# A change to a kernel

A Trainium2 kernel in raw Bass. Each change is traced through the code before it is run; then its result is given, and at the end why.

## The inputs

From the reference program:

~~~python
kernel_name = 'mk_gps_d1_gnn_r8_508ab7'
~~~

The reference program's inputs, by name, type and shape:

~~~text
x: float32 [1250, 1024]
src: int32 [20000]
dst: int32 [20000]
L0_gnn_W: float32 [1024, 1024]
L0_gnn_b: float32 [1024]
L0_mix_Wq: float32 [1024, 1024]
L0_mix_bq: float32 [1024]
L0_mix_Wk: float32 [1024, 1024]
L0_mix_bk: float32 [1024]
L0_mix_Wv: float32 [1024, 1024]
L0_mix_bv: float32 [1024]
L0_mix_Wo: float32 [1024, 1024]
L0_mix_bo: float32 [1024]
L0_mix_orf: float32 [256, 64]
L0_ffn_gate_w: float32 [8, 1024]
L0_ffn_gate_b: float32 [8]
L0_ffn_expert_w: float32 [8, 1024, 1024]
L0_ffn_expert_b: float32 [8, 1024]
~~~

## The kernel

This version passes the check below. Parts that the changes do not touch are left out, as marked.

~~~python
from contextlib import ExitStack
import concourse.bass as bass
from concourse import mybir
P = 128
N, D = 1250, 1024
TT = -(-N // P)
NP = TT * P
LAST = N - (TT - 1) * P
KT = D // P
CW = 512
NC = D // CW
H, DK, M = 16, 64, 256
MH = M // P
# ... lines 14 to 16 left out
PAIRS = -(-EDGES // PAIR) + 1
MAXT = (2 * N + 2 * (P - 1)) // P + 1 + 2 * (E - 2) + 1
FAR = 4096
# ... lines 20 to 26 stand in the diff
EPS_PHI = 1e-6
QW = 256
NQ = D // QW
# ... lines 30 to 35 left out
START = 5
PHI_SCALE = float(DK) ** -0.25
SQ_SCALE = (1.0 / (2.0 * DK ** 0.5) / PHI_SCALE) ** 0.5
# ... lines 39 to 47 left out
ds = bass.ds
def gps_layer(nc, x, dst_pairs, src_cols, dst_cols, wg, bg, wq, bq, wk, bk, wv, bv, wo, bo, orf,
              gate_w, gate_b, expert_w, expert_b, out):
    x2n_half = [nc.dram_tensor(f"x2n_half{c}", [NP, CW], F32, kind="Internal").ap() for c in range(NC)]
    h_half = nc.dram_tensor("h_half", [TT, P, CW], F32, kind="Internal").ap()
    rests = nc.dram_tensor("count_rests", [TT + 1, P, NP], F32R, kind="Internal").ap()
    y1 = nc.dram_tensor("y1_scratch", [NC, TT, P, CW], F32, kind="Internal").ap()
    ctx = ExitStack()
    with ctx:
        def sem(name):
            return ctx.enter_context(nc.semaphore(name))
        def keep(name, shape, dt, where=ctx):
            return where.enter_context(nc.sbuf_tensor(name, shape, dt))
# ... lines 61 to 69 stand in the diff
        deg = keep("deg", [P, TT], F32)
        biasT = keep("biasT", [P, 3, KT], F32)
        PB = ctx.enter_context(nc.psum_tensor("PB", [P, 8 * 512], F32))
        s0 = ExitStack()
        s1 = ExitStack()
        hrf = keep("hrf", [P, 2, TT, QW], F32, s1)
        s1.close()
        hr = keep("hr", [P, 2, TT, QW], F32R, s0)
        s1 = ExitStack()
        wqh0 = keep("wqh0", [P, KT, QW], F32R, s1)
        wql0 = keep("wql0", [P, KT, QW], F32R, s1)
        iota = keep("iota", [P, NP], F16, s1)
        sc = keep("sc", [P, 2 * PAIRS], F32, s1)
        dc = keep("dc", [P, 2 * PAIRS], F32, s1)
        s1.close()
        hh = keep("hh", [P, 2, TT, QW], F32R, s0)
        s0.close()
# ... lines 87 to 90 left out
        attnT = keep("attnT", [P, KT, NP], F32, s0)
        s0.close()
        s0 = ExitStack()
        xg = keep("xg", [P, NC, CW], F32, s0)
        s1 = ExitStack()
        mwh1 = keep("mwh1", [P, KT, D], F32R, s1)
        s1.close()
        s1 = ExitStack()
# ... lines 99 to 102 left out
        s1.close()
        s0.close()
        slot0 = keep("slot0", [P, D * TT], F32)
        pa = ExitStack()
        xh = keep("xh", [P, KT, NP], F32R, pa)
        xl = keep("xl", [P, KT, NP], F32R, pa)
# ... lines 109 to 118 stand in the diff
        pb.close()
        pb = ExitStack()
        sci = keep("sci", [P, 2 * PAIRS], I32, pb)
# ... lines 122 to 134 left out
        pb.close()
        pb = ExitStack()
        ATf = keep("ATf", [P, TT, NP], F32, pb)
        pb.close()
        AT = keep("AT", [P, TT, NP], F32R, pa)
# ... lines 140 to 142 left out
        pb = ExitStack()
        wqh1 = keep("wqh1", [P, KT, QW], F32R, pb)
        wql1 = keep("wql1", [P, KT, QW], F32R, pb)
        ohs = keep("ohs", [P, 4, NP], BF16, pb)
# ... lines 147 to 149 left out
        degacc = keep("degacc", [P, NP], F32, pb)
        dscr = keep("dscr", [P, P], F32, pb)
        rngi = keep("rngi", [1, 4, TT], I32, pb)
        spill = keep("spill", [P, 2, QW], F32, pb)
        lsum = keep("lsum", [P, TT], F32, pb)
# ... lines 155 to 160 stand in the diff
        keep("hw_first", [P, 2, 2, KT, P], F32, pb)
        xrow = keep("xrow", [P, RING, QW], F32, pb)
        resty = keep("resty", [P, QW], F32, pb)
        pb.close()
        hw = keep("hw", [P, 3, 2, KT, P], F32R, pa)
        pb = ExitStack()
        bob = keep("bob", [P, D], F32, pb)
# ... lines 168 to 176 stand in the diff
        pa.close()
        last_raw = ohs[:, 0:2, :].rearrange("p a n -> p (a n)").bitcast(F32)
# ... lines 179 to 184 left out
        pa.close()
        x2 = keep("x2", [P, TT, D], F32)
        pr = ExitStack()
# ... lines 188 to 252 left out
        def bank(b, n=CW):
            return PB[:, 512 * b:512 * b + n]
# ... lines 255 to 298 left out
        class Rows:
            def __init__(self, name, chunks):
# ... lines 301 to 303 left out
                self.wready = sem(f"{name}_wready")
# ... lines 305 to 308 left out
        ro = Rows("ro", NC)
# ... lines 310 to 320 left out
        a_cst = sem("a_cst")
# ... lines 322 to 330 left out
        exp_done = sem("exp_done")
        kph_ready = sem("kph_ready")
        qph_ready = sem("qph_ready")
        kv_done = sem("kv_done")
        kv_evac = sem("kv_evac")
# ... lines 336 to 341 stand in the diff
        s_xhat = sem("s_xhat")
        x2t_done = sem("x2t_done")
# ... lines 344 to 374 left out
        def apart(eng):
            eng.sem_inc(s_apart, 1)
# ... lines 377 to 394 left out
        def graph_over(eng):
            eng.wait_ge(g_free, TILES)
            for i in range(RING):
                eng.wait_ge(g_out[i], stored(i, TILES))
        def rest_tiles(eng):
            eng.wait_ge(rest_count, 1)
            return eng.value_load(fixi[0:1, 0:1], min_val=1, max_val=TT * TT)
# ... lines 402 to 404 left out
        def block_of(i):
            return nc.s_assert_within(i, 0, TT - 1, skip_runtime_bounds_check_because="n is below TT * TT, and 205 / 2048 is a tenth for it")
# ... lines 407 to 413 stand in the diff
            sp.dma_start(sci[:, :], src_cols).then_inc(s_edges[1], 16)
            sp.dma_start(dci[:, :], dst_cols).then_inc(s_edges[2], 16)
# ... lines 416 to 424 left out
            for i in range(SPILL, TILES):
                q, t = i // TT, i % TT
                if i == DEG_AT:
                    sp.wait_ge(at_done, TT)
                    sp.dma_start(bg0, bg[:, 0:CW].rearrange("a (s n) -> a s n", n=QW).broadcast_to([P, 2, QW])).then_inc(s_bias[3], 16)
                sp.wait_ge(tile_evac, i + 1)
                sp.dma_start(h_half[t, :, (q % 2) * QW:(q % 2 + 1) * QW], spill[:, i % 2, :]).then_inc(h_stored[i % 2], 16)
            def load_weights(r, w, c):
                for k in range(KT):
                    i = KT * c + k
                    if i >= 4:
                        sp.wait_ge(r.wready, i - 3)
# ... lines 437 to 449 left out
            sp.dma_start(bob[:, :], bo.broadcast_to([P, D])).then_inc(s_bias[4], 16)
# ... lines 451 to 456 left out
            sp.dma_start(bg1[:, :, :], bg[:, CW:D].rearrange("a (s n) -> a s n", n=QW).broadcast_to([P, 2, QW])).then_inc(s_bias[3], 16)
            sp.dma_start(hraw[:, :, :], wk[0]).then_inc(a_raw, 16)
            for u in range(TILES):
# ... lines 460 to 466 left out
                if u == TT + 4:
                    sp.wait_ge(a_w, START + 1)
                    sp.dma_start(hraw[:, :, :], wv[0]).then_inc(a_raw, 16)
            sp.wait_ge(g_done, TILES)
            sp.dma_start(qf[:, 0:M], orf).then_inc(a_orf, 16)
            sp.wait_ge(a_w, START + 2)
            sp.dma_start(hraw[:, :, :], wq[0]).then_inc(a_raw, 16)
            with sp.Fori(1, KT) as j:
                for i, w in enumerate((wk, wv, wq)):
                    sp.wait_ge(a_w, START + 3 * j + i)
                    sp.dma_start(hraw[:, :, :], w[ds(j, 1)].rearrange("a p k n -> (a p) k n")).then_inc(a_raw, 16)
# ... lines 478 to 482 left out
            sp.dma_start(gb[:, :], gate_b.broadcast_to([P, E])).then_inc(s_bias[6], 16)
# ... lines 484 to 486 left out
            with sp.Fori(1, TT // 2) as g:
                for i in range(2):
                    sp.wait_ge(ro.free, 2 * g + 1 + i)
                    sp.dma_start(yrow[:, i, :], y1[0, ds(2 * g + i, 1)].rearrange("a p n -> (a p) n")).then_inc(o_y[i], 16)
# ... lines 491 to 496 left out
            def load_bias(e):
                sp.dma_start(ebb[:, :], expert_b[ds(e, 1)].broadcast_to([P, D])).then_inc(eb_ready, 16)
# ... lines 499 to 553 left out
        def _(pool):
# ... lines 555 to 589 left out
            for t in range(TT):
                pool.wait_ge(ln_a, 3 * t + 3)
                g.tensor_scalar(varx[:, t:t + 1], ssq[:, t:t + 1], 1.0 / D, EPS_LN, ALU.mult, ALU.add).then_inc(s_rstd, 1)
# ... lines 593 to 595 left out
                g.tensor_scalar(xn_tile(t), xn_tile(t), negmean[:, t:t + 1], rstd[:, t:t + 1], ALU.add,
                                ALU.mult).then_inc(s_xn, 1)
            def low_quarter(q):
                for k in range(KT):
                    i = KT * q + k
                    pool.wait_ge(w_high, i + 1)
                    g.tensor_tensor(wql[q % 2][:, k, :], raw_g[:, i % 4, :], wqh[q % 2][:, k, :].bitcast(F32),
                                    ALU.subtract).then_inc(w_ready, 1)
            def degrees(b):
                pool.wait_ge(at_evac, b + 3)
                pool.wait_ge(s_pchain, b + 1)
                g.tensor_tensor(degacc[:, :], degacc[:, :], counts(b), ALU.add).then_inc(s_pchain, 1)
                pool.wait_ge(s_pchain, b + 2)
                g.tensor_tensor(counts(b).bitcast(F32R), counts(b), AT[:, b, :].bitcast(F32), ALU.subtract).then_inc(rest_made, 1)
# ... lines 610 to 626 left out
            def split_head(j, i):
# ... lines 628 to 632 left out
                g.tensor_tensor(hw[:, i, 1], hraw[:, :, :], hw[:, i, 0].bitcast(F32), ALU.subtract).then_inc(a_w, 1)
            rest_pool = rest_tiles(pool)
            def load_rest(b, t):
                g.dma_start(restb[:, :], rests[ds(b, 1), :, ds(t * P, P)].rearrange("a p n -> (a p) n")).then_inc(rest_ready, 16)
# ... lines 637 to 639 left out
            def add_rests(q):
                with pool.Fori(0, rest_pool) as n:
                    b, t = rest_tile(n)
                    k = rest_pool * q + n
                    pool.wait_ge(rest_taken, k + START + 1)
# ... lines 645 to 647 left out
                    g.dma_start(y1[q // 2, ds(t, 1), :, (q % 2) * QW:(q % 2 + 1) * QW].rearrange("a p n -> (a p) n"), resty[:, :],
                                accum_op=ALU.add).then_inc(rest_added, 16)
# ... lines 650 to 654 left out
            for u in range(TILES):
# ... lines 656 to 659 left out
                g.tensor_tensor(xrow[:, u % RING, :], xrow[:, u % RING, :], bob[:, q * QW:(q + 1) * QW], ALU.add).then_inc(xb_ready, 1)
# ... lines 661 to 668 left out
            def split_slab(r, c, k):
# ... lines 670 to 672 left out
                g.tensor_tensor(wl[c][:, k, :], raw[:, k % 4, :], wh[c][:, k, :].bitcast(F32), ALU.subtract).then_inc(r.wready, 1)
            graph_over(pool)
            g.memset(orfn[:, :, :].bitcast(F32), -1.0).then_inc(a_cst, 1)
            g.memset(vt[:, :, :, DK:DK + 1], 1.0).then_inc(a_cst, 1)
            g.memset(tk[:, :, N:NP].bitcast(F32), 0.0).then_inc(a_cst, 1)
# ... lines 678 to 684 stand in the diff
            g.tensor_tensor(orfn[0:64, 0], qf[0:64, 0:M], orfh[0:64, :].bitcast(F32), ALU.subtract).then_inc(a_cst, 1)
            g.tensor_tensor(orfn[64:128, 1], qf[64:128, 0:M], orfh[64:128, :].bitcast(F32), ALU.subtract).then_inc(a_cst, 1)
            pool.wait_ge(a_cst, 10)
            split_head(0, 2)
# ... lines 689 to 699 stand in the diff
            g.iota(thr[:, :, :], [[0, E], [P, TT]], base=P, channel_multiplier=0,
                   allow_small_or_imprecise_dtypes=True).then_inc(s_route_const, 1)
# ... lines 702 to 716 left out
            def low(k):
                pool.wait_ge(mw_high, k + 1)
                g.tensor_tensor(mwl0[:, k, :], mraw[0][:, k, :], mwh0[:, k, :].bitcast(F32),
                                ALU.subtract).then_inc(mw_ready, 1)
            for t in range(TT):
                pool.wait_ge(s_mean, t + 1)
                g.tensor_scalar(varx[:, t:t + 1], aggr[:, t, 1:2], EPS_LN, None, ALU.add).then_inc(s_rstd2, 1)
# ... lines 724 to 727 left out
            def gather_half(T, c):
                pool.wait_ge(mt_trans, START + 2 * T - 1 + c if c else START + 2 * T - 1)
                apart(pool)
                g.tensor_copy(here[:, c:c + 1], slots[:, ds(T, 1)]).then_inc(here_ready, 1)
# ... lines 732 to 742 left out
            def aim(T):
                apart(pool)
                g.tensor_copy(there[:, :], target[:, ds(T, 1)]).then_inc(there_ready, 1)
            def add_tile(T):
# ... lines 747 to 750 left out
                g.indirect_dma_start(out[:, :], bass.IndirectOffsetOnAxis(ap=there[:, 0:1], axis=0),
                                     ybuf[:, :, :].rearrange("p c n -> p (c n)"), None, bounds_check=N - 1,
                                     oob_is_err=False, compute_op=ALU.add).then_inc(y_added, 16)
# ... lines 754 to 774 left out
        def _(act):
            a = nc.scalar
            for b in range(TT):
                act.wait_ge(s_x[b], 16)
                act.wait_ge(ln_a, 3 * b)
                a.activation(junk, xn_tile(b), ACT.Identity, accum_out=sums[:, b:b + 1]).then_inc(ln_a, 1)
                act.wait_ge(ln_a, 3 * b + 1)
                a.mul(negmean[:, b:b + 1], sums[:, b:b + 1], -1.0 / D).then_inc(ln_a, 1)
# ... lines 783 to 792 left out
            def rest_squares(b):
                act.wait_ge(rest_made, b + 1)
                a.activation(PB[:, 1536 * (b % 2):1536 * (b % 2) + NP], counts(b), ACT.Square, accum_out=lsum[:, b:b + 1]).then_inc(rest_sum, 1)
# ... lines 796 to 818 left out
            for i in range(TILES):
# ... lines 820 to 830 left out
                if i < SPILL:
                    to = hrf[:, q, t, :]
                else:
                    to = spill[:, i % 2, :]
                    if i >= SPILL + 2:
                        act.wait_ge(h_stored[i % 2], 16 * ((i - SPILL) // 2))
                a.activation(to, bank(7 - i % 2, QW), ACT.Copy).then_inc(tile_evac, 1)
# ... lines 838 to 852 left out
            act.wait_ge(a_cst, 10)
            act.wait_ge(s_bias[0], 48)
            act.wait_ge(xt_low, 2 * TT)
            def project(j, i, wi):
                c0, n = THIRDS[i % 3]
                act.wait_ge(proj_done, 6 + 9 * j + 3 * wi + i % 3 + 1)
                act.wait_ge(t_done, START + 6 * j + i)
                act.wait_ge(sq_ready, START + 6 * j + i)
                apart(act)
                a.activation(qf[:, 0:n], bank(i % 3, n), ACT.Identity,
                             bias=biasT[:, wi, ds(j, 1)]).then_inc(qf_ready, 1)
                act.wait_ge(qf_ready, 3 + 6 * j + i + 1)
                act.wait_ge(phi_done, START + 22 * j + KEYS_OVER[i])
                a.activation(tk[0:64, 0, c0:c0 + n], qf[0:64, 0:n], ACT.Copy)
                a.activation(tk[64:128, 1, c0:c0 + n], qf[64:128, 0:n], ACT.Copy).then_inc(t_hi, 1)
                one, two = squares[i % 2]
                act.wait_ge(s_done, START + 6 * j + i)
                a.activation(one[64:96, 0:n], qf[0:32, 0:n], ACT.Square, scale=SQ_SCALE)
                a.activation(two[64:96, 0:n], qf[32:64, 0:n], ACT.Square, scale=SQ_SCALE)
                a.activation(one[0:32, 0:n], qf[64:96, 0:n], ACT.Square, scale=SQ_SCALE)
                a.activation(two[0:32, 0:n], qf[96:128, 0:n], ACT.Square, scale=SQ_SCALE).then_inc(sq_ready, 1)
# ... lines 874 to 887 stand in the diff
                             bias=biasT[:, 1, ds(j, 1)]).then_inc(vt_ready, 1)
            def high_slab(k):
                act.wait_ge(ro.raw[k % 4], ro.before + 16 * (k // 4 + 1))
                a.activation(wh0[:, k, :], raw[:, k % 4, :], ACT.Copy).then_inc(ro.whigh, 1)
# ... lines 892 to 901 stand in the diff
                values(j, 1)
            def pair(j, last):
# ... lines 904 to 915 left out
                if not last:
# ... lines 917 to 922 left out
                if last:
                    for k in range(4, KT):
                        high_slab(k)
                    a.activation(sth[:, 0, 0:KT - 1], attnT[:, 0:KT - 1, 0:P], ACT.Copy).then_inc(first_high, 1)
# ... lines 927 to 949 left out
            for t in range(TT):
                if t < TT - 2:
                    act.wait_ge(ro.done, TT + t + 1)
# ... lines 953 to 963 left out
            a.activation(gd[:, 1, :], gd[:, 0, :], ACT.Exp).then_inc(s_ge, 1)
            def prepare(T, h):
                act.wait_ge(mt_trans, START + 2 * T + h + 1)
# ... lines 967 to 970 left out
            def scale_bias(T, e):
# ... lines 972 to 975 left out
                a.mul(ebg[:, :], ebb[:, :], gate[:, ds(T, 1)]).then_inc(bias_scaled, 1)
# ... lines 977 to 994 left out
        def _(dve):
# ... lines 996 to 1076 left out
            def take_rests(q):
                with dve.Fori(0, rest_dve) as n:
# ... lines 1079 to 1081 left out
                    dve.wait_ge(rest_over, k + START)
                    v.tensor_scalar(resty[:, :], bank(3, QW), dis[:, ds(at, 1)], None, ALU.mult).then_inc(rest_taken, 1)
            for u in range(TILES):
# ... lines 1085 to 1089 left out
                v.scalar_tensor_tensor(out=xrow[:, u % RING, :], in0=bank(4 + u % 4, QW), scalar=dis[:, t:t + 1],
                                       in1=xrow[:, u % RING, :], op0=ALU.mult, op1=ALU.add).then_inc(g_free, 1)
                for b in range(TT):
                    if q in (1, 2) and t == 2 + b * 7 // TT:
# ... lines 1094 to 1096 left out
                        v.tensor_tensor(hrf[:, q - 1, b, :], hrf[:, q - 1, b, :], bg1[:, q - 1, :], ALU.add).then_inc(h_bias, 1)
                        low_scaled(q + 1, b)
            take_rests(NQ - 1)
            def lows(r, src, T, p, at):
                dve.wait_ge(r.high, T + 1)
                v.tensor_tensor(stl[:, p], src[:, :, at], sth[:, p].bitcast(F32), ALU.subtract).then_inc(r.low, 1)
# ... lines 1103 to 1115 left out
            dve.wait_ge(a_cst, 10)
            def stack_lows(j, i):
                c0, n = THIRDS[i % 3]
                dve.wait_ge(qf_ready, 3 + 6 * j + i + 1)
                dve.wait_ge(phi_done, START + 22 * j + KEYS_OVER[i])
# ... lines 1121 to 1124 left out
                v.tensor_tensor(tk[0:64, 1, c0:c0 + n], qf[64:128, 0:n], tk[64:128, 1, c0:c0 + n].bitcast(F32),
                                ALU.subtract).then_inc(t_done, 1)
            def stack_squares(j, i):
                c0, n = THIRDS[i % 3]
                one, two = squares[i % 2]
                dve.wait_ge(sq_ready, START + 6 * j + i + 1)
                v.tensor_tensor(one[0:96, 0:n], one[0:96, 0:n], two[0:96, 0:n], ALU.add).then_inc(s_hi, 1)
                dve.wait_ge(s_hi, 2 * (6 * j + i) + 1)
                v.tensor_copy(nk[64:96, 0, c0:c0 + n], one[64:96, 0:n])
                v.tensor_copy(nk[0:32, 1, c0:c0 + n], one[0:32, 0:n]).then_inc(s_hi, 1)
            def stack_rests(j, i):
                c0, n = THIRDS[i % 3]
                one, two = squares[i % 2]
                dve.wait_ge(s_hi, 2 * (6 * j + i) + 2)
                v.tensor_tensor(nk[96:128, 0, c0:c0 + n], one[64:96, 0:n], nk[64:96, 0, c0:c0 + n].bitcast(F32), ALU.subtract)
                v.tensor_tensor(nk[32:64, 1, c0:c0 + n], one[0:32, 0:n], nk[0:32, 1, c0:c0 + n].bitcast(F32),
                                ALU.subtract).then_inc(s_done, 1)
            def stack(j, i):
                stack_lows(j, i)
                stack_squares(j, i)
                stack_rests(j, i)
            def key_eps(j, h, i):
# ... lines 1147 to 1157 stand in the diff
            def pair(j, last):
# ... lines 1159 to 1186 stand in the diff
                        keep_values(i - 2)
                key_eps(j, 0, 4)
                for i in range(2, 4):
                    keep_values(i)
                keep_products(0)
                for i in range(4):
                    key_eps(j, 1, i)
                stack(j, 3)
# ... lines 1195 to 1236 stand in the diff
                    key_eps(j + 1, 0, 0)
                else:
                    for k in range(6, KT):
# ... lines 1240 to 1247 stand in the diff
            pairs(dve, pair)
            def finish_residual(c, t, p, T, g):
                dve.wait_ge(o_y[p], 16 * (TT // 2 * c + g + 1))
                half = x2[:, ds(t, 1), ds(c * CW, CW)].rearrange("p a n -> p (a n)")
                v.tensor_tensor(half, bank(6 + p), yrow[:, p, :], ALU.add).then_inc(ro.free, 1)
                dve.wait_ge(ro.free, T + 3)
                v.bn_stats(stats[:, ds(t, 1), ds(c, 1), :].rearrange("p t c s -> p (t c s)"), half).then_inc(s_stats, 1)
            attention_over(dve)
            dve.wait_ge(ro.high, 1)
            v.tensor_tensor(stl[:, 0, KT - 1], attnT[:, KT - 1, 0:P], sth[:, 0, KT - 1].bitcast(F32), ALU.subtract).then_inc(ro.low, 1)
            row_pass(ro, attnT, finish_residual, 0)
            def normalize(t):
# ... lines 1260 to 1263 left out
                v.tensor_scalar(xhat[:, t % 2, :], x2[:, t, :], aggr[:, t, 0:1], rstd[:, t:t + 1], ALU.subtract,
                                ALU.mult).then_inc(s_xhat, 1)
            def first_low(k):
                dve.wait_ge(mw_high, k + 1)
                dve.wait_ge(mw_ready, k)
                v.tensor_tensor(mwl0[:, k, :], mraw[0][:, k, :], mwh0[:, k, :].bitcast(F32),
                                ALU.subtract).then_inc(mw_ready, 1)
            def choose(t):
                dve.wait_ge(lg_done, t + 1)
                v.tensor_tensor(lg[:, t, :], bank(4 + t % 2, E), gb[:, :], ALU.add).then_inc(lg_taken, 1)
# ... lines 1274 to 1277 left out
            for t in range(TT):
# ... lines 1279 to 1281 left out
                dve.wait_ge(ro.done, TT + t + 1)
                dve.wait_ge(o_y[p], 16 * (TT // 2 + t // 2 + 1))
                v.tensor_tensor(x2[:, t, CW:D], bank(6 + p), yrow[:, p, :], ALU.add).then_inc(ro.free, 1)
                dve.wait_ge(ro.free, TT + t + 3)
# ... lines 1286 to 1302 left out
            v.tensor_tensor(gd[:, 0, :], mx[:, :, 1:2].rearrange("p t a -> p (t a)"),
                            mx[:, :, 0:1].rearrange("p t a -> p (t a)"), ALU.subtract).then_inc(s_gd, 1)
# ... lines 1305 to 1315 left out
            v.tensor_tensor(both[:, :, :], oneh[:, 0], oneh[:, 1], ALU.add).then_inc(s_both, 1)
# ... lines 1317 to 1425 left out
        def _(pe):
            mm = nc.tensor.matmul
# ... lines 1428 to 1464 left out
            for i in range(TILES):
# ... lines 1466 to 1474 left out
                if i == REST_AT + 1:
                    pe.wait_ge(rest_sum, TT)
                    mm(bank(3, TT)[0:1, :], ones[:, 0:1], lsum[:, :], start=True, stop=True).then_inc(s_deg, 1)
# ... lines 1478 to 1488 left out
            def multiply_rests(q):
                with pe.Fori(0, rest_pe) as n:
# ... lines 1491 to 1493 left out
                    pe.wait_ge(rest_taken, k + START)
# ... lines 1495 to 1512 left out
            def row_tile(r, c, T, p):
                pe.wait_ge(r.low, T + 1)
                pe.wait_ge(r.free, T + 1)
                for k in range(KT):
                    pe.wait_ge(r.wready, KT * c + k + 1)
# ... lines 1518 to 1522 left out
            def project_third(j, wi, i, between=None):
                c0, n = THIRDS[i]
                pe.wait_ge(a_w, START + 3 * j + wi + 1)
                if wi == 0:
                    pe.wait_ge(qf_ready, 6 * j + i + 1)
                elif wi == 1:
                    pe.wait_ge(qf_ready, 3 + 6 * j + i + 1)
                else:
                    pe.wait_ge(vt_ready, 3 * j + i + 1)
                for k in range(KT):
                    mm(bank(i, n), hw[:, wi, 0, k, :], xh[:, k, c0:c0 + n], start=(k == 0), stop=False)
                    mm(bank(i, n), hw[:, wi, 0, k, :], xl[:, k, c0:c0 + n], start=False, stop=False)
                    ins = mm(bank(i, n), hw[:, wi, 1, k, :], xh[:, k, c0:c0 + n], start=False, stop=(k == KT - 1))
                    if between and k < KT - 1:
                        between(k)
                ins.then_inc(proj_done, 1)
            def key_features(j, h, i):
                f = 5 * h + i
                pe.wait_ge(exp_done, 22 * j + f + 1)
                pe.wait_ge(t_done, START + 6 * j + KEYS_NEED[i])
                pe.wait_ge(s_done, START + 1 + 6 * j + KEYS_NEED[i])
                for q in range(2):
                    at = slice((2 * i + q) * P, (2 * i + q + 1) * P)
                    o = bank(3 + f % 2)[:, q * M:(q + 1) * M]
                    mm(o, tk[:, h, at], orfh[:, :], start=True, stop=False)
                    ins = mm(o, nk[:, h, at], orfn[:, h], start=False, stop=True)
                ins.then_inc(phi_done, 1)
# ... lines 1550 to 1556 stand in the diff
                                                  vT[:, (t0 + q) * P:(t0 + q + 1) * P], ident[:, :])
                    ins.then_inc(aux_done, 1)
# ... lines 1559 to 1565 stand in the diff
                        ins = mm(bank(5)[:, m * (DK + 1):(m + 1) * (DK + 1)], kphi[0:n, t, m * P:(m + 1) * P],
                                 vt[0:n, t, h, :], start=(t == 0), stop=(t == TT - 1))
                    if last_one == MH * TT:
                        ins.then_inc(kv_done, 1)
                def query_features(h, i):
                    f = 10 + 6 * h + i
                    m = slice(i % 2 * P, i % 2 * P + P)
                    c0, n = THIRDS[i // 2]
                    pe.wait_ge(exp_done, 22 * j + f + 1)
                    pe.wait_ge(t_done, START + 6 * j + 4 + (i // 2 if h == 0 else 2))
                    pe.wait_ge(s_done, START + 1 + 6 * j + 4 + (i // 2 if h == 0 else 2))
# ... lines 1577 to 1597 stand in the diff
                turn_values(0)
                key_features(j, 0, 3)
                turn_values(1)
# ... lines 1601 to 1604 left out
                key_values(0, 0, MH * TT)
                key_features(j, 1, 1)
                project_third(j, 2, 0)
                key_features(j, 1, 2)
                key_features(j, 1, 3)
                project_third(j, 2, 1)
                key_features(j, 1, 4)
                project_third(j, 2, 2)
                key_values(1, 0, TT)
                query_features(0, 0)
# ... lines 1615 to 1649 stand in the diff
            key_features(0, 0, 0)
            project_third(0, 1, 1)
            pairs(pe, pair)
            with pe.Fori(0, TT // 2) as g:
                for p in range(2):
                    row_tile(ro, 0, 2 * g + p, p)
            def logits(t):
                if t >= 2:
                    pe.wait_ge(lg_taken, t - 1)
                for k in range(KT):
                    if k % 4 == 0:
                        pe.wait_ge(x2t_evac, 2 * t + k // 4 + 1)
                    ins = mm(bank(4 + t % 2, E), x2T[:, t % 2, k, :], gw[:, k, :], start=(k == 0), stop=(k == KT - 1))
# ... lines 1663 to 1784 left out
~~~

## The check

Each version is built for the chip and then run in the instruction-level simulator with its race detector on. The run must end, and the outputs must be finite and agree with the reference within bounds. A version can fail by a data race, a semaphore race, a deadlock, NaN or inf, wrong values, a read of memory that it has not written, or a refusal by the build. The simulator fills memory that was never written with NaN and refuses most reads of bytes that still belong to an earlier tile.

## Change 1, to the kernel above

~~~diff
--- before.py
+++ after.py
@@ -20,7 +20,6 @@
 CHUNKS = ((0, 512), (512, 512), (1024, NP - 1024))
 THIRDS = ((0, 418), (418, 416), (834, N - 834))
 KEYS_OVER = (-4, -2, 0, 7, 9, 10)
-TURNED = (-3, -2, -2, -1, 0)
 VALUE_TILES = ((0, 3), (3, 3), (6, 2), (8, 2))
 KEYS_NEED = (1, 2, 2, 3, 3)
 EPS_LN = 1e-5
@@ -61,9 +60,6 @@
         ident = keep("ident", [P, P], F32)
         ones = keep("ones", [P, P], F32)
         dis = keep("dis", [P, TT], F32)
-        sums = keep("sums", [P, TT], F32)
-        negmean = keep("negmean", [P, TT], F32)
-        ssq = keep("ssq", [P, TT], F32)
         varx = keep("varx", [P, TT], F32)
         rstd = keep("rstd", [P, TT], F32)
         mhalf = keep("mhalf", [P, TT], F32)
@@ -109,10 +105,13 @@
         pb = ExitStack()
         tk = keep("tk", [P, 2, NP], F32R, pb)
         nk = keep("nk", [P, 2, NP], F32R, pb)
-        qphi = keep("qphi", [P, MH, NP], F32, pb)
-        vT = qphi[:, 0, :]
-        kphi = keep("kphi", [P, TT, M], F32, pb)
-        att = kphi[:, :, 0:P]
+        ps = ExitStack()
+        qexp = keep("qexp", [P, MH, NP], F32, ps)
+        vT = qexp[:, 0, :]
+        kphi = keep("kphi", [P, TT, M], F32, ps)
+        ps.close()
+        ql = keep("ql", [P, MH, NP], F32R, pb)
+        qh = keep("qh", [P, MH, NP], F32R, pb)
         vt = keep("vt", [P, TT, 2, DK + 1], F32, pb)
         chunk = keep("chunk", [P, 3, THIRDS[0][1]], F32, pb)
         qf = chunk[:, 0, :]
@@ -155,6 +154,9 @@
         fixf = keep("fixf", [1, 1], F32, pb)
         fixi = keep("fixi", [1, 1], I32, pb)
         oddi = keep("oddi", [1, TT], I32, pb)
+        sums = keep("sums", [P, TT], F32, pb)
+        negmean = keep("negmean", [P, TT], F32, pb)
+        ssq = keep("ssq", [P, TT], F32, pb)
         pb.close()
         hraw = keep("hraw", [P, KT, P], F32, pa)
         pb = ExitStack()
@@ -168,9 +170,10 @@
         restb = keep("restb", [P, P], F32R, pb)
         bg1 = keep("bg1", [P, 2, QW], F32, pb)
         pb.close()
-        kvs = keep("kvs", [P, 2, MH, DK + 1], F32, pa)
+        kvh = keep("kvh", [P, MH, 2 * DK], F32R, pa)
+        kvl = keep("kvl", [P, MH, 2 * DK], F32R, pa)
+        eps = keep("eps", [P, 1], F32, pa)
         more_squares = keep("more_squares", [P, 2, THIRDS[0][1]], F32, pa)
-        rec = keep("rec", [P, TT // 2], F32, pa)
         squares = ((chunk[:, 1, :], chunk[:, 2, :]), (more_squares[:, 0, :], more_squares[:, 1, :]))
         orfh = keep("orfh", [P, M], F32R, pa)
         orfn = keep("orfn", [P, 2, M], F32R, pa)
@@ -336,6 +339,8 @@
         aux_done = sem("aux_done")
         aux_evac = sem("aux_evac")
         rec_done = sem("rec_done")
+        qh_ready = sem("qh_ready")
+        kv_high = sem("kv_high")
         s_stats = sem("s_stats")
         s_mean = sem("s_mean")
         s_rstd2 = sem("s_rstd2")
@@ -407,7 +412,7 @@
         def products_over(eng):
             eng.wait_ge(proj_done, 6 + 9 * KT)
         def attention_over(eng):
-            eng.wait_ge(aux_evac, 12 * KT + 2)
+            eng.wait_ge(aux_evac, 10 * KT + 2)
         @block.sync
         def _(sp):
             sp.dma_start(dpi[:, :], dst_pairs).then_inc(s_edges[0], 16)
@@ -678,7 +683,8 @@
             g.memset(nk[:, :, N:NP].bitcast(F32), 0.0).then_inc(a_cst, 1)
             g.memset(chunk[:, 1:3, :], 0.0).then_inc(a_cst, 1)
             g.memset(more_squares[:, :, :], 0.0).then_inc(a_cst, 1)
-            g.memset(qphi[:, :, N:NP], 1.0).then_inc(a_cst, 1)
+            g.memset(attnT[:, :, N:NP], 1.0)
+            g.memset(eps[:, :], EPS_PHI).then_inc(a_cst, 1)
             pool.wait_ge(a_orf, 16)
             g.tensor_copy(orfh[:, :], qf[:, 0:M]).then_inc(a_cst, 1)
             pool.wait_ge(a_cst, 8)
@@ -689,11 +695,12 @@
             with pool.Fori(0, KT - 1) as j:
                 pool.wait_ge(kph_ready, 10 * j + 1)
                 split_head(j + 1, 0)
-                pool.wait_ge(aux_done, START + 12 * j + 4)
+                pool.wait_ge(aux_done, START + 10 * j + 4)
                 split_head(j + 1, 1)
                 pool.wait_ge(qph_ready, 12 * j + 4)
                 split_head(j + 1, 2)
             attention_over(pool)
+            pool.wait_ge(ro.wready, KT)
             split_weights(ro, 1)
             g.iota(iota8[:, :, :], [[0, TT], [1, E]], base=0, channel_multiplier=0,
                    allow_small_or_imprecise_dtypes=True).then_inc(s_route_const, 1)
@@ -874,14 +881,13 @@
             def key_exp(j, h, i):
                 f = 5 * h + i
                 act.wait_ge(kv_done, START + 2 * j + h)
-                if h == 0:
-                    act.wait_ge(aux_done, START + 12 * j + TURNED[i])
+                act.wait_ge(aux_done, START + 10 * j)
                 act.wait_ge(phi_done, START + 22 * j + f + 1)
                 a.activation(kphi[:, 2 * i:2 * i + 2, :], bank(3 + f % 2).rearrange("p (t m) -> p t m", t=2),
                              ACT.Exp, scale=PHI_SCALE).then_inc(exp_done, 1)
             def values(j, i):
                 c0, n = THIRDS[i]
-                act.wait_ge(aux_done, START + 12 * j - 4)
+                act.wait_ge(aux_done, START + 10 * j)
                 act.wait_ge(proj_done, 6 + 9 * j + 3 + i + 1)
                 apart(act)
                 a.activation(vT[:, c0:c0 + n], bank(i, n), ACT.Identity,
@@ -892,10 +898,14 @@
             def query_exp(j, h, i):
                 f = 10 + 6 * h + i
                 c0, n = THIRDS[i // 2]
-                act.wait_ge(aux_done, START + 12 * j + 4 + 2 * h)
+                act.wait_ge(aux_done, START + 10 * j + 4 + (i // 2 + 1 if h else 0))
                 act.wait_ge(phi_done, START + 22 * j + f + 1)
-                a.activation(qphi[:, i % 2, c0:c0 + n], bank(3 + f % 2, n), ACT.Exp,
+                a.activation(qexp[:, i % 2, c0:c0 + n], bank(3 + f % 2, n), ACT.Exp,
                              scale=PHI_SCALE).then_inc(exp_done, 1)
+                act.wait_ge(exp_done, 2 + 22 * j + f + 1)
+                act.wait_ge(kv_done, START + 2 * j + 2)
+                a.activation(qh[:, i % 2, c0:c0 + n], qexp[:, i % 2, c0:c0 + n], ACT.Identity,
+                             bias=eps[:, :]).then_inc(qh_ready, 1)
             def begin_pair(j):
                 values(j, 0)
                 key_exp(j, 0, 0)
@@ -1147,11 +1157,12 @@
                 dve.wait_ge(exp_done, 2 + 22 * j + 5 * h + i + 1)
                 v.tensor_scalar(kphi[:, 2 * i:2 * i + 2, :], kphi[:, 2 * i:2 * i + 2, :], EPS_PHI, None,
                                 ALU.add).then_inc(kph_ready, 1)
-            def query_eps(j, h, i):
+            def query_low(j, h, i):
                 c0, n = THIRDS[i // 2]
-                dve.wait_ge(exp_done, 2 + 22 * j + 10 + 6 * h + i + 1)
-                v.tensor_scalar(qphi[:, i % 2, c0:c0 + n], qphi[:, i % 2, c0:c0 + n], EPS_PHI, None,
-                                ALU.add).then_inc(qph_ready, 1)
+                dve.wait_ge(qh_ready, 12 * j + 6 * h + i + 1)
+                v.scalar_tensor_tensor(out=ql[:, i % 2, c0:c0 + n], in0=qexp[:, i % 2, c0:c0 + n], scalar=EPS_PHI,
+                                       in1=qh[:, i % 2, c0:c0 + n].bitcast(F32), op0=ALU.add,
+                                       op1=ALU.subtract).then_inc(qph_ready, 1)
             def low_slab(k):
                 dve.wait_ge(ro.whigh, k + 1)
                 v.tensor_tensor(wl0[:, k, :], raw[:, k % 4, :], wh0[:, k, :].bitcast(F32), ALU.subtract).then_inc(ro.wready, 1)
@@ -1159,28 +1170,29 @@
                 def keep_values(i):
                     t0, nt = VALUE_TILES[i]
                     dve.wait_ge(kv_done, START + 2 * j)
-                    dve.wait_ge(aux_done, START + 12 * j + i + 1)
+                    dve.wait_ge(aux_done, START + 10 * j + i + 1)
                     v.tensor_copy(vt[:, t0:t0 + nt, :, 0:DK],
                                   bank(6 + i % 2, nt * P).rearrange("p (t h d) -> p t h d", t=nt, h=2)).then_inc(aux_evac, 1)
                 def keep_products(h):
-                    dve.wait_ge(aux_done, START + 12 * j)
+                    both_ = bank(5, MH * (DK + 1)).rearrange("p (m d) -> p m d", m=MH)
+                    sums_ = both_[:, :, DK:DK + 1].broadcast_to([P, MH, DK])
+                    vals, dens = slice(DK * h, DK * h + DK), slice(DK - DK * h, 2 * DK - DK * h)
+                    dve.wait_ge(aux_done, START + 10 * j + 7 * h)
                     dve.wait_ge(kv_done, START + 2 * j + h + 1)
-                    v.tensor_copy(kvs[:, h, :, :], bank(5, MH * (DK + 1)).rearrange("p (m d) -> p m d", m=MH)).then_inc(kv_evac, 1)
+                    v.tensor_copy(kvh[:, :, vals], both_[:, :, 0:DK])
+                    v.tensor_copy(kvh[:, :, dens], sums_).then_inc(kv_high, 1)
+                    dve.wait_ge(kv_high, 2 * j + h + 1)
+                    v.tensor_tensor(kvl[:, :, vals], both_[:, :, 0:DK], kvh[:, :, vals].bitcast(F32), ALU.subtract)
+                    v.tensor_tensor(kvl[:, :, dens], sums_, kvh[:, :, dens].bitcast(F32), ALU.subtract).then_inc(kv_evac, 1)
                 def keep_outputs(h, i):
-                    f = 4 + 2 * h + i
-                    half = bank(6 + f % 2, 5 * (DK + 1)).rearrange("p (t d) -> p t d", t=5)
-                    dve.wait_ge(aux_done, START + 12 * j + f + 1)
-                    dve.wait_ge(aux_evac, 2 + 12 * j + f)
-                    v.reciprocal(rec[:, :], half[:, :, DK:DK + 1].rearrange("p t a -> p (t a)")).then_inc(rec_done, 1)
-                    dve.wait_ge(rec_done, 4 * j + 2 * h + i + 1)
-                    v.tensor_tensor(att[:, 5 * i:5 * i + 5, DK * h:DK * h + DK], half[:, :, 0:DK],
-                                    rec[:, :].rearrange("p (t a) -> p t a", a=1).broadcast_to([P, 5, DK]),
-                                    ALU.mult).then_inc(aux_evac, 1)
-                def keep_turned(i):
-                    t0, nt = VALUE_TILES[i]
-                    dve.wait_ge(aux_done, START + 12 * j + 8 + i + 1)
-                    v.tensor_copy(attnT[:, ds(j, 1), t0 * P:(t0 + nt) * P].rearrange("p a n -> p (a n)"),
-                                  bank(6 + i % 2, nt * P)).then_inc(aux_evac, 1)
+                    f = 4 + 3 * h + i
+                    c0, n = THIRDS[i]
+                    vals, dens = slice(DK * h, DK * h + DK), slice(DK - DK * h, 2 * DK - DK * h)
+                    to = attnT[vals, ds(j, 1), c0:c0 + n].rearrange("p a n -> p (a n)")
+                    dve.wait_ge(aux_done, START + 10 * j + f + 1)
+                    v.reciprocal(to, bank(6 + f % 2, n)[dens, :]).then_inc(rec_done, 1)
+                    dve.wait_ge(rec_done, 6 * j + 3 * h + i + 1)
+                    v.tensor_tensor(to, bank(6 + f % 2, n)[vals, :], to, ALU.mult).then_inc(aux_evac, 1)
                 for i in range(1, 4):
                     key_eps(j, 0, i)
                     if i >= 2:
@@ -1195,42 +1207,45 @@
                 key_eps(j, 1, 4)
                 stack(j, 4)
                 stack(j, 5)
-                keep_products(1)
-                for i in range(6):
-                    query_eps(j, 0, i)
+                for i in range(4):
+                    query_low(j, 0, i)
                 keep_outputs(0, 0)
+                for i in range(4, 6):
+                    query_low(j, 0, i)
+                keep_outputs(0, 1)
                 if not last:
                     stack_lows(j + 1, 0)
                 else:
                     for k in range(2):
                         low_slab(k)
-                keep_outputs(0, 1)
-                if last:
+                keep_outputs(0, 2)
+                keep_products(1)
+                for i in range(2):
+                    query_low(j, 1, i)
+                if not last:
+                    stack_squares(j + 1, 0)
+                else:
                     for k in range(2, 4):
                         low_slab(k)
-                for i in range(2):
-                    query_eps(j, 1, i)
-                if not last:
-                    stack_squares(j + 1, 0)
-                query_eps(j, 1, 2)
+                for i in range(2, 4):
+                    query_low(j, 1, i)
                 if not last:
                     stack_rests(j + 1, 0)
-                for i in range(3, 6):
-                    query_eps(j, 1, i)
+                keep_outputs(1, 0)
+                for i in range(4, 6):
+                    query_low(j, 1, i)
                 if not last:
                     stack_lows(j + 1, 1)
-                keep_outputs(1, 0)
+                keep_outputs(1, 1)
                 if not last:
                     stack_squares(j + 1, 1)
                     stack_rests(j + 1, 1)
                 else:
                     for k in range(4, 6):
                         low_slab(k)
-                keep_outputs(1, 1)
+                keep_outputs(1, 2)
                 if not last:
                     stack_lows(j + 1, 2)
-                keep_turned(0)
-                keep_turned(1)
                 if not last:
                     stack_squares(j + 1, 2)
                     stack_rests(j + 1, 2)
@@ -1240,8 +1255,6 @@
                         low_slab(k)
                     dve.wait_ge(first_high, 1)
                     v.tensor_tensor(stl[:, 0, 0:KT - 1], attnT[:, 0:KT - 1, 0:P], sth[:, 0, 0:KT - 1].bitcast(F32), ALU.subtract)
-                keep_turned(2)
-                keep_turned(3)
             for i in range(3):
                 stack(0, i)
             key_eps(0, 0, 0)
@@ -1550,7 +1563,7 @@
             def pair(j, last):
                 def turn_values(i):
                     t0, nt = VALUE_TILES[i]
-                    pe.wait_ge(aux_evac, 12 * j + i + 1)
+                    pe.wait_ge(aux_evac, 10 * j + i + 1)
                     pe.wait_ge(vt_ready, 3 * j + (1, 2, 3, 3)[i])
                     for q in range(nt):
                         ins = nc.tensor.transpose(bank(6 + i % 2)[:, q * P:(q + 1) * P],
@@ -1559,7 +1572,7 @@
                 def key_values(h, first, last_one):
                     pe.wait_ge(kv_evac, START + 2 * j + h)
                     pe.wait_ge(kph_ready, 10 * j + 5 * h + 5)
-                    pe.wait_ge(aux_evac, 2 + 12 * j + 4)
+                    pe.wait_ge(aux_evac, 2 + 10 * j + 4)
                     for i in range(first, last_one):
                         m, t = i // TT, i % TT
                         n = LAST if t == TT - 1 else P
@@ -1577,21 +1590,28 @@
                     mm(bank(3 + f % 2, n), orfh[:, m], tk[:, h, c0:c0 + n], start=True, stop=False)
                     mm(bank(3 + f % 2, n), orfn[:, h, m], nk[:, h, c0:c0 + n], start=False, stop=True).then_inc(phi_done, 1)
                 def outputs(h, i):
-                    f = 4 + 2 * h + i
-                    pe.wait_ge(aux_evac, 12 * j + f + 1)
-                    pe.wait_ge(qph_ready, 12 * j + 6 * h + (4 if i == 0 else 6))
-                    for q in range(5):
-                        t = 5 * i + q
-                        for m in range(MH):
-                            ins = mm(bank(6 + f % 2)[:, q * (DK + 1):(q + 1) * (DK + 1)],
-                                     qphi[:, m, t * P:(t + 1) * P], kvs[:, h, m, :], start=(m == 0), stop=(m == MH - 1))
+                    f = 4 + 3 * h + i
+                    c0, n = THIRDS[i]
+                    pe.wait_ge(aux_evac, 10 * j + f + 1)
+                    pe.wait_ge(kv_evac, START + 2 * j + h + 1)
+                    pe.wait_ge(qph_ready, 12 * j + 6 * h + 2 * i + 2)
+                    o = bank(6 + f % 2, n)
+                    for m in range(MH):
+                        mm(o, kvh[:, m, :], qh[:, m, c0:c0 + n], start=(m == 0), stop=False)
+                        mm(o, kvl[:, m, :], qh[:, m, c0:c0 + n], start=False, stop=False)
+                        ins = mm(o, kvh[:, m, :], ql[:, m, c0:c0 + n], start=False, stop=(m == MH - 1))
                     ins.then_inc(aux_done, 1)
-                def turn(i):
-                    t0, nt = VALUE_TILES[i]
-                    pe.wait_ge(aux_evac, 12 * j + 8 + i + 1)
-                    for q in range(nt):
-                        ins = nc.tensor.transpose(bank(6 + i % 2)[:, q * P:(q + 1) * P], att[:, t0 + q, :], ident[:, :])
-                    ins.then_inc(aux_done, 1)
+                def around_first(k):
+                    if k % 4 == 2:
+                        query_features(0, 2 + k // 4)
+                def around_second(k):
+                    if k % 4 == 2:
+                        query_features(0, 4 + k // 4)
+                def around_third(k):
+                    if k == 1:
+                        outputs(0, 2)
+                    elif k in (0, 3, 5, 6):
+                        query_features(1, (0, None, None, 1, None, 2, 3)[k])
                 key_features(j, 0, 1)
                 project_third(j, 1, 2)
                 key_features(j, 0, 2)
@@ -1615,35 +1635,33 @@
                 key_values(1, TT, MH * TT)
                 query_features(0, 1)
                 if last:
-                    for i in range(2, 6):
+                    for i in range(2, 4):
                         query_features(0, i)
-                    query_features(1, 0)
-                else:
-                    project_third(j + 1, 0, 0, lambda k: query_features(0, 2 + k // 4) if k % 4 == 2 else None)
-                    project_third(j + 1, 0, 1, lambda k: query_features(0, 4 + k // 4) if k % 4 == 2 else None)
-                    query_features(1, 0)
-                pe.wait_ge(kv_evac, START + 2 * j + 1)
-                outputs(0, 0)
-                query_features(1, 1)
-                outputs(0, 1)
-                if last:
-                    for i in range(2, 5):
+                    outputs(0, 0)
+                    for i in range(4, 6):
+                        query_features(0, i)
+                    outputs(0, 1)
+                    for i in range(2):
+                        query_features(1, i)
+                    outputs(0, 2)
+                    for i in range(2, 4):
                         query_features(1, i)
                 else:
-                    project_third(j + 1, 0, 2, lambda k: query_features(1, 2 + k // 2) if k % 2 == 1 else None)
-                query_features(1, 5)
-                pe.wait_ge(kv_evac, START + 2 * j + 2)
+                    project_third(j + 1, 0, 0, around_first)
+                    outputs(0, 0)
+                    project_third(j + 1, 0, 1, around_second)
+                    outputs(0, 1)
+                    project_third(j + 1, 0, 2, around_third)
                 outputs(1, 0)
+                for i in range(4, 6):
+                    query_features(1, i)
                 outputs(1, 1)
                 if not last:
                     project_third(j + 1, 1, 0)
-                turn(0)
-                turn(1)
+                outputs(1, 2)
                 if not last:
                     key_features(j + 1, 0, 0)
                     project_third(j + 1, 1, 1)
-                turn(2)
-                turn(3)
             for i in range(3):
                 project_third(0, 0, i)
             project_third(0, 1, 0)
~~~

### Trace

1. Hunks in order.
 - `TURNED` goes.
 - `sums`, `negmean`, `ssq` move from the base into the `pb` that holds `oddi`.
 - `qexp` and `kphi` go in a stack `ps`, closed before `ql` and `qh` are kept.
 - `kvs` and `rec` become `kvh`, `kvl`, `eps`.
 - Semaphores `qh_ready`, `kv_high` are new.
 - `attention_over` wants 10 * KT + 2.
 - Pool: padding memset moves to `attnT`, `eps` is set, `aux_done` stride is 10, and `ro.wready` is waited for.
 - Act: `key_exp`, `values`, `query_exp` waits change, and a `qh` write is added.
 - DVE: `query_low`, a new `keep_products` and `keep_outputs`, no `keep_turned`, new order.
 - PE: six `outputs` per pair on banks 6 and 7, no `turn`, new interleave.

2. Overlays. `qexp` is 2 * 1280 * 4 = 10240 bytes and `kphi` is 10 * 256 * 4 = 10240. After `ps.close()`, `ql` takes the bytes of `qexp` and `qh` those of `kphi`. `tk` to `chunk` remain 20480 + 20480 + 5200 + 5016 = 51176, as before. `vt` and `chunk` do not move relative to `tk`.

3. Can `qh` overwrite `kphi` too early? `query_exp` waits `kv_done, START + 2 * j + 2`. That count comes from `key_values(1, TT, MH * TT)`, the last reader of `kphi`. Next pair, `key_exp` waits `aux_done, START + 10 * j`, so `outputs(1, 2)` of the pair before is complete. It had waited `qph_ready` 12j + 12, so every DVE read of `qh` is over too.

4. Can `qexp` be written over live `vT` or `ql`? For h = 0 the wait is START + 10j + 4, all four transposes. For h = 1, i = 0, 2, 4 it is +5, +6, +7, meaning `outputs(0, 0)`, `(0, 1)`, `(0, 2)`, exactly the readers of that third. `query_low` writes `ql` over `qexp` element for element, in place, after `qh_ready`. Act waits on its own `exp_done` between Exp and Identity.

5. Aux counts. Base of `aux_evac` is 2, of `aux_done` is 5. Use u waits `aux_evac` u + 1, so use u - 2 is evacuated. A pair has 4 + 6 = 10 uses, an even number, so banks alternate across pairs; f = 4..9 gives banks 6,7,6,7,6,7. Final count is 82 = 10 * 8 + 2. `rec_done` gets 6 per pair and waits 6j + 3h + i + 1, which matches. `qh_ready` gets 12 per pair.

6. `keep_products`. Head 0 waits for aux 10j, so the last pair's outputs have finished with `kvh`/`kvl`. Head 1 waits 10j + 7, so `outputs(0, 2)` (f = 6) is complete. Two copies precede one `kv_high` increment; the PSUM material in the Trainium skill calls the VectorE queue strict FIFO, and increments attached to engine instructions fire at completion, so the second copy's signal stands behind the first. Next pair's `key_values(0, ...)` waits `kv_evac` START + 2j + 2 before touching bank 5.

7. Values. For h = 0, `vals` = 0:64 and `dens` = 64:128. For h = 1, `vals` = 64:128 and `dens` = 0:64. Columns of `kvh` become output partitions, so one half holds numerators and the other repeated denominators. The three products are high*high, low*high, high*low, one `start=True` per bank. The `reciprocal` writes `to`, then the product waits `rec_done`. Only one operand is PSUM in each `tensor_tensor`. Output is 418 * 4 = 1672 bytes, under one 2 KiB bank; the stationary is 128 by 128. Each F32R operand is written by an engine instruction into an F32R tensor.

8. Deadlock, middle pair. PE order: thirds 0 with q(0,2), q(0,3); outputs(0,0); third 1 with q(0,4), q(0,5); outputs(0,1); third 2 with q(1,0), outputs(0,2), q(1,1), q(1,2), q(1,3); outputs(1,0); q(1,4), q(1,5); outputs(1,1).
 - outputs(0,0) needs `qph_ready` 12j + 2, and DVE gives four first.
 - outputs(0,2) needs 12j + 6 and `keep_outputs(0, 0)`. Both precede `stack_lows(j + 1, 0)` on DVE.
 - `stack_lows(j + 1, 0)` needs phi count 22j + 18, q(1,1), which PE issues after outputs(0,2) without needing `keep_outputs(0, 2)`.
 - outputs(1,0) needs `keep_products(1)` and `query_low(1, 1)`, both behind that `stack_lows`. A cycle exists only if act puts `project` for (j + 1, 0) behind `query_exp(j, 1, 4)`.

9. Act's order is in left-out lines 904 to 922, which the diff leaves alone. The printed old DVE order took `stack_lows(j + 1, 0)` and `stack_squares(j + 1, 0)` before `query_eps(j, 1, 2)`, which fits an early `project`. The tail also holds: `stack_lows(j + 1, 1)` still follows the sixth query item, and third 2 needs q(1,5), which PE issues after outputs(1,0). No printed line makes a cycle.

10. New kv wait on act, first pair: `key_values(1, ...)` needs `kph_ready` 10, all key exps, earlier on act, plus `stack(j, 3)`. PE's q(0,0) needs `t_done` only to the fourth stack. This resolves without `query_exp`.

11. The `attnT` padding memset lands on `hr`/`hh` bytes (40960 together). `graph_over(pool)` covers the tile matmuls. `add_rests` runs on pool and waits `rest_taken` for each product, so rest matmuls are over; its call site is unseen. The memset has no increment, but the `eps` memset behind it does. Each Q7 core takes the second only after its share of the first, so the count 7 covers both. `a_cst` totals still give 8 and 10. Act reads `eps` after `a_cst` 10.

12. After the loop, `attention_over` no longer implies `low_slab(6)` and `(7)`. Pool and DVE both raise `ro.wready`; `pool.wait_ge(ro.wready, KT)` restores that order, and DVE reaches 8 unaided. `first_high` reads pairs before the last; act's `kv_done` wait reaches DVE's `keep_products` of the last pair, behind all those writes.

13. Space. `kvh` + `kvl` + `eps` is 2052 bytes against 1060 for `kvs` + `rec`, so about 1 KiB grows, with 120 bytes taken from the base. The total cannot be formed. `sums`, `negmean` and `ssq` are used in the first normalisation, before the later tenants; what an earlier `pb` holds at those offsets is left out.

14. Weighed up, no printed line yields a fault. The riskiest new access is `qh` over `kphi`, closed by `act.wait_ge(kv_done, START + 2 * j + 2)` and `aux_done, START + 10 * j`. Residual risk is act's hidden order, the moved `sums` and the space total. The forecast is a pass.

Verdict before the run: it passes the check (chance of passing: 80 in 100).

### Result

The version passed the check. It also gave the right result on a Trainium2 chip.

## Why change 1 passed

A near version failed with a semaphore race:

~~~text
SemaphoreRace: Pool (I-1456) increments semaphore 163:ro_whigh from 8 to 9 and is not ordered after DVE (I-5296)'s wait for it >= 7, which can be met by Activation (I-2726) (incremented it to 7) and also by this update: on hardware the wait may pass after either.
~~~

From that version to this one:

~~~diff
--- before.py
+++ after.py
@@ -701,4 +701,5 @@
                 split_head(j + 1, 2)
             attention_over(pool)
+            pool.wait_ge(ro.wready, KT)
             split_weights(ro, 1)
             g.iota(iota8[:, :, :], [[0, TT], [1, E]], base=0, channel_multiplier=0,
~~~

The weakest place is the last pair's end. `attention_over` now waits for `aux_evac` 10 * 8 + 2 = 82, reached by the last `keep_outputs(1, 2)`. DVE runs `low_slab(6)` and `low_slab(7)` only after that. In the earlier kernel the count was 98, and `keep_turned(2)` and `keep_turned(3)`, which supplied its last two increments, stood after the slabs, so `attention_over(pool)` also implied that DVE had met every `ro.whigh` wait.

With the turns removed, Pool could enter `split_weights(ro, 1)` while DVE still stood before `dve.wait_ge(ro.whigh, k + 1)`. The near version shows this: Pool raises `ro_whigh` from 8 to 9 unordered with DVE's wait for 7, which matches `low_slab(6)` with k + 1 = 7. Act's `high_slab` is the increment that wait is meant for.

`pool.wait_ge(ro.wready, KT)` is the only line that differs. `low_slab` increments `ro.wready` once for each of 8 slabs, and Pool's own increments for the second half come after this wait. So count 8 means that `low_slab(7)` has completed, and both DVE waits on `ro.whigh` were met before. The deciding rule comes from the message: an increment that could meet a wait but that the wait did not count must be ordered after the wait, or after the increments that the wait counted. Whether the near version would go wrong on a chip was not run.

The trace in hindsight. Step 12 decided it: it saw that `attention_over` no longer covers `low_slab(6)` and `low_slab(7)`, and that the new wait restores the order. It named `ro.wready` as the shared semaphore; the near run's message names `ro_whigh`, which the same wait also protects. The recounts hold: 82, 2052 against 1060 bytes, phi count 22j + 18, and `a_cst` 7, 8 and 10. Steps 9, 11 and 13 rested partly on left-out lines: Act's order, where `add_rests` is called, and the space total with the moved `sums`. The pass settles all three for the build and the simulator, and the chip result was also right.

To carry over. When a removal or reordering moves the last increment behind a phase-end wait, list the work now issued after that increment and check that every wait in it on a semaphore shared with the next phase, or else the increments which that wait counts, is ordered before the next phase's increments.
